# A change to a kernel

A Trainium2 kernel in Tile for eight cores. Each change is traced through the code before it is run; then its result is given, and at the end why.

## The inputs

From the reference program:

~~~python
kernel_name = 'mk_decoder_postln_d1_seqx_r8_dc769d'
~~~

The reference program's inputs, by name, type and shape, before any split over the cores:

~~~text
x: bfloat16 [2, 512, 128]
ctx_1024: bfloat16 [2, 32, 128]
L0_attn_ln1_w: bfloat16 [128]
L0_attn_ln1_b: bfloat16 [128]
L0_attn_q_w: bfloat16 [128, 128]
L0_attn_q_b: bfloat16 [128]
L0_attn_k_w: bfloat16 [128, 128]
L0_attn_k_b: bfloat16 [128]
L0_attn_v_w: bfloat16 [128, 128]
L0_attn_v_b: bfloat16 [128]
L0_attn_o_w: bfloat16 [128, 128]
L0_attn_o_b: bfloat16 [128]
L0_attn_ln2_w: bfloat16 [128]
L0_attn_ln2_b: bfloat16 [128]
L0_attn_fc_w: bfloat16 [512, 128]
L0_attn_fc_b: bfloat16 [512]
L0_attn_proj_w: bfloat16 [128, 512]
L0_attn_proj_b: bfloat16 [128]
L0_xattn_Wq: bfloat16 [128, 128]
L0_xattn_bq: bfloat16 [128]
L0_xattn_Wk: bfloat16 [128, 128]
L0_xattn_bk: bfloat16 [128]
L0_xattn_Wv: bfloat16 [128, 128]
L0_xattn_bv: bfloat16 [128]
L0_ffn_w_g: bfloat16 [128, 8]
L0_ffn_c_fc: bfloat16 [8, 128, 512]
L0_ffn_c_proj: bfloat16 [8, 512, 128]
~~~

## The kernel

This version passes the check below.

~~~python
from contextlib import ExitStack
import numpy as np
import ml_dtypes
import concourse.bass as bass
from concourse import mybir
BF = mybir.dt.bfloat16
F32 = mybir.dt.float32
ALU = mybir.AluOpType
ACT = mybir.ActivationFunctionType
AX = mybir.AxisListType
EPS = 1e-5
CAP = 320.0
ROOT = float(np.sqrt(128.0))
SCALE = 1.0 / ROOT
def input_shard_spec():
    return {
        "x": ("core_a", ("core_b", "hbm"), None),
        "ctx_1024": ("core_a", None, None),
    }
RFC, RO, RP, RBK, RBV, RVB, RONE = 0, 4, 5, 6, 7, 8, 32
def _consts():
    bf = ml_dtypes.bfloat16
    p = np.arange(128)
    h, d = p // 8, p % 8
    same_h = h[:, None] == h[None, :]
    picks = np.zeros((128, 2))
    picks[[RVB + 1, RONE], 0] = 1.0
    picks[[RVB + 2, RONE], 1] = 1.0
    first = np.concatenate([np.eye(128), d[:, None] == d[None, :], picks], axis=1)
    collect = np.stack([same_h & (d[None, :] == e) for e in range(8)], axis=1)
    token = 8 * (p % 16) + p // 16
    upper = token[:, None] < token[None, :]
    eight = np.broadcast_to(p[:, None] < 8, (128, 128))
    center = np.eye(128) - 1.0 / 128
    place = p[:, None] == token[None, :]
    second = np.concatenate([same_h, collect.reshape(128, 1024), center, upper, eight, place], axis=1)
    before = np.zeros((8, 128, 128))
    for r in range(8):
        before[r, :r, :] = 1.0
    as_bf = lambda a: np.ascontiguousarray(a.astype(np.float32).astype(bf))
    return as_bf(first), as_bf(second), as_bf(before.reshape(1024, 128))
def _split(v):
    high = float(np.float32(v).astype(ml_dtypes.bfloat16))
    return high, float(np.float32(v - high).astype(ml_dtypes.bfloat16))
def kernel(tc, ins, outs):
    with tc.manual_schedule():
        _body(tc, ins, outs)
def _body(tc, ins, outs):
    nc = tc.nc
    out = outs[0]
    first_np, second_np, before_np = _consts()
    c_first = nc.inline_tensor(first_np, name="c_first")
    c_second = nc.inline_tensor(second_np, name="c_second")
    c_before = nc.inline_tensor(before_np, name="c_before")
    groups = [list(range(8))]
    with (
        tc.sbuf_pool(name="w", bufs=1) as W,
        tc.sbuf_pool(name="s", bufs=1) as S,
        tc.tile_pool(name="ps", bufs=1, space=bass.MemoryType.PSUM) as P,
        ExitStack() as stack,
    ):
        def psum(bank, shape, dt=F32, name=None):
            return P.tile(shape, dt, name=name or f"ps{bank}", tag=f"b{bank}")
        nc.scalar.preload_act_table_set("natural_log_exp_and_others")
        ones = W.tile([128, 128], BF, name="ones")
        nc.vector.memset(ones[:], 1.0)
        junk = [psum(0, [128, 512], name="junk")]
        def warm(n, width=128):
            for _ in range(n):
                nc.tensor.matmul(junk[0][:, 512 - width : 512], lhsT=ones[:], rhs=ones[:, 0:1].to_broadcast([128, width]), start=True, stop=True)
        def load(name, shape, src, eng=None, dt=BF):
            t = W.tile(shape, dt, name=name)
            (eng or nc.sync).dma_start(out=t[:], in_=src)
            return t
        vb, kbias, qbias, rows, rows2 = (W.tile([128, 128], BF, name=n) for n in ("vb", "kbias", "qbias", "rows", "rows2"))
        nc.vector.memset(vb[:], 0.0)
        for t in (kbias, qbias):
            nc.vector.memset(t[:], 0.0)
            nc.vector.memset(t[RONE : RONE + 1, :], 1.0)
        nc.vector.memset(rows[:], 0.0)
        nc.vector.memset(rows2[:], 0.0)
        def row(tile, i, key, eng=None):
            (eng or nc.sync).dma_start(out=tile[i : i + 1, :], in_=ins[key][None, :])
        col = lambda k: ins[k][:].rearrange("(p o) -> p o", o=1)
        x_sb = load("x_sb", [128, 128], ins["x"][0, :, :])
        ln1, ln1b = W.tile([128, 1], BF, name="ln1"), W.tile([128, 1], BF, name="ln1b")
        nc.gpsimd.dma_start(out=ln1[:], in_=col("L0_attn_ln1_w"))
        first = load("first", [128, 258], c_first[:, :])
        wv = load("wv", [128, 128], ins["L0_attn_v_w"][:, :])
        nc.gpsimd.dma_start(out=ln1b[:], in_=col("L0_attn_ln1_b"))
        wk = load("wk", [128, 128], ins["L0_attn_k_w"][:, :])
        wq = load("wq", [128, 128], ins["L0_attn_q_w"][:, :], nc.gpsimd)
        row(vb, RVB, "L0_attn_v_b")
        row(kbias, RVB + 1, "L0_attn_k_b")
        row(qbias, RVB + 2, "L0_attn_q_b")
        prw = load("prw", [128, 4, 128], ins["L0_attn_proj_w"].rearrange("c (j f) -> c j f", j=4))
        second = load("second", [128, 1664], c_second[:, :])
        wo = load("wo", [128, 128], ins["L0_attn_o_w"][:, :])
        fcw = load("fcw", [128, 4, 128], ins["L0_attn_fc_w"].rearrange("(j f) c -> f j c", j=4))
        row(rows, RO, "L0_attn_o_b")
        nc.sync.dma_start(out=rows[RFC : RFC + 4, :], in_=ins["L0_attn_fc_b"][:].rearrange("(j f) -> j f", j=4))
        cfc, cpr = [], []
        def load_cfc(i):
            cfc.append(load(f"cfc{i}", [128, 2, 512], ins["L0_ffn_c_fc"][2 * i : 2 * i + 2, :, :].rearrange("e d f -> d e f")))
        ctx = load("ctx", [32, 128], ins["ctx_1024"][0, :, :])
        xwq = load("xwq", [128, 128], ins["L0_xattn_Wq"][:, :])
        xwk = load("xwk", [128, 128], ins["L0_xattn_Wk"][:, :])
        row(rows2, RBK, "L0_xattn_bk")
        for i in range(4):
            load_cfc(i)
        pid = nc.sync.partition_id()
        before = load("before", [128, 128], c_before[bass.ds(pid * 128, 128), :])
        for i in range(8):
            cpr.append(W.tile([128, 4, 128], BF, name=f"cpr{i}"))
        def load_cpr(i):
            nc.sync.dma_start(out=cpr[i][:], in_=ins["L0_ffn_c_proj"][i, :, :].rearrange("(j f) c -> f j c", j=4))
        for i in range(6):
            load_cpr(i)
        place = first[:, 0:128].rearrange("p (a b) -> p b a", b=8)
        ident, dmat = first[:, 0:128], first[:, 128:256]
        same_h = second[:, 0:128]
        collect = second[:, 128:1152].rearrange("p (e j) -> p e j", e=8)
        center, upper, eight, order = (second[:, 1152 + 128 * i : 1280 + 128 * i] for i in range(4))
        st = W.tile([128, 9], F32, name="st")
        nc.vector.memset(st[:, 6:8], 0.0)
        nc.vector.memset(st[:, 8:9], 128.0 * EPS)
        mhalf = W.tile([128, 1], F32, name="mhalf")
        nc.vector.memset(mhalf[:], -0.5)
        pexp = W.tile([128, 128], BF, name="pexp")
        nc.vector.memset(pexp[:], 0.0)
        epsc = W.tile([128, 2], BF, name="epsc")
        for i, v in enumerate(_split(np.sqrt(128.0 * EPS))):
            nc.vector.memset(epsc[:, i : i + 1], v)
        accx = S.tile([128, 129], F32, name="accx")
        nc.vector.memset(accx[:, 128:129], float(np.sqrt(128.0 * EPS)))
        asum = S.tile([128, 1], F32, name="asum")
        vx = W.tile([128, 146], BF, name="vx")
        nc.vector.memset(vx[:], 0.0)
        for i, v in enumerate(_split(np.sqrt(EPS))):
            nc.vector.memset(vx[0:32, (128, 137)[i] : (129, 138)[i]], v)
        allc = W.tile([128, 16], BF, name="allc")
        nc.vector.memset(allc[:], 0.0)
        def pick(i, n=128):
            return ident[:, i : i + 1].to_broadcast([128, n])
        def pick1(i):
            return first[:, 256 + i : 257 + i].to_broadcast([128, 128])
        def mm(out, lhsT, rhs, start=False, stop=False, **kw):
            nc.tensor.matmul(out, lhsT=lhsT, rhs=rhs, start=start, stop=stop, **kw)
        def stats(src, name):
            nc.vector.bn_stats(out=st[:, 0:6], in_=src)
            mv = S.tile([128, 2], F32, name=name + "_mv")
            nc.vector.bn_aggr(out=mv[:], in_=st[:])
            rs = S.tile([128, 1], BF, name=name + "_rs")
            ln = S.tile([128, 1], F32, name=name + "_ln")
            nc.scalar.activation(out=ln[:], in_=mv[:, 1:2], func=ACT.Ln)
            nc.scalar.activation(out=rs[:], in_=ln[:], func=ACT.Exp, scale=-0.5)
            return mv, rs
        scrap = S.tile([128, 1], F32, name="scrap")
        def halve(high, low, src, scale=1.0):
            nc.vector.tensor_scalar(out=high, in0=src, scalar1=scale, scalar2=None, op0=ALU.mult)
            nc.vector.scalar_tensor_tensor(out=low, in0=src, scalar=scale, in1=high, op0=ALU.mult, op1=ALU.subtract)
        def meet(src):
            nc.vector.tensor_copy(scrap[:], src)
        every = W.tile([128, 1024], BF, name="every")
        cc = stack.enter_context(tc.collective(replica_groups=groups, shared_outs=[allc[:], every[:]], sems=3))
        warm(9, 256)
        warm(3)
        spread = W.tile([128, 8, 128], BF, name="spread")
        nc.gpsimd.tensor_copy(
            spread[:].rearrange("p e (h d) -> p e h d", d=8),
            ident.rearrange("p (h e o) -> p e h o", e=8, o=1).to_broadcast([128, 8, 16, 8]),
        )
        ln2 = W.tile([128, 2], BF, name="ln2")
        xwv = load("xwv", [128, 128], ins["L0_xattn_Wv"][:, :], nc.gpsimd)
        ob = load("ob", [128, 1], col("L0_attn_o_b"), nc.gpsimd)
        row(rows2, RBV, "L0_xattn_bv", nc.gpsimd)
        nc.gpsimd.dma_start(out=ln2[:, 0:1], in_=col("L0_attn_ln2_w"))
        nc.gpsimd.dma_start(out=ln2[:, 1:2], in_=col("L0_attn_ln2_b"))
        row(rows2, RP, "L0_attn_proj_b", nc.gpsimd)
        pb = load("pb", [128, 1], col("L0_attn_proj_b"), nc.gpsimd)
        bq = load("bq", [128, 1], col("L0_xattn_bq"), nc.gpsimd)
        wg = load("wg", [128, 8], ins["L0_ffn_w_g"][:, :], nc.gpsimd)
        mv1, rs1 = stats(x_sb[:], "ln1")
        nmean = S.tile([128, 1], BF, name="nmean")
        nc.vector.tensor_scalar(out=nmean[:], in0=mv1[:, 0:1], scalar1=-1.0, scalar2=None, op0=ALU.mult)
        wtp = [psum(b, [128, 128], BF) for b in (6, 5, 0)]
        wT = [W.tile([128, 128], BF, name=f"wT{j}") for j in range(3)]
        tp, rsb1 = psum(1, [128, 128]), psum(4, [128, 128])
        mm(tp[:], x_sb[:], place, start=True)
        mm(tp[:], nmean[:].to_broadcast([128, 128]), place, stop=True)
        nc.tensor.transpose(wtp[0][:], wv[:], ident)
        mm(rsb1[:], rs1[:].to_broadcast([128, 128]), place, start=True, stop=True)
        nc.tensor.transpose(wtp[1][:], wk[:], ident)
        for j in (0, 1):
            nc.scalar.copy(wT[j][:], wtp[j][:])
        ln1w = W.tile([128, 1], F32, name="ln1w")
        nc.vector.tensor_copy(ln1w[:], ln1[:, 0:1])
        xw = S.tile([128, 128], F32, name="xw")
        nc.vector.tensor_scalar(out=xw[:], in0=tp[:], scalar1=ln1w[:], scalar2=None, op0=ALU.mult)
        xnT = S.tile([128, 128], BF, name="xnT")
        meet(rsb1[:, 0:1])
        nc.vector.tensor_tensor(out=xnT[:], in0=rsb1[:], in1=xw[:], op=ALU.mult)
        v_ps, kb, qb = (psum(b, [128, 128]) for b in (2, 7, 6))
        def bias(out, t, p):
            mm(out[:], t[:], p, start=True)
        def shift(out, j):
            mm(out[:], wT[j][:], ln1b[:].to_broadcast([128, 128]))
        def project(out, j):
            mm(out[:], wT[j][:], xnT[:], stop=True)
        warm(1)
        bias(v_ps, vb, pick(RVB))
        shift(v_ps, 0)
        nc.tensor.transpose(wtp[2][:], wq[:], ident)
        nc.scalar.copy(wT[2][:], wtp[2][:])
        bias(kb, kbias, pick1(0))
        project(v_ps, 0)
        shift(kb, 1)
        project(kb, 1)
        bias(qb, qbias, pick1(1))
        shift(qb, 2)
        project(qb, 2)
        vT = S.tile([128, 128], BF, name="vT")
        nc.vector.tensor_copy(vT[:], v_ps[:])
        vra, vrb, vrc = psum(4, [128, 2, 128]), psum(2, [128, 2, 128]), psum(5, [128, 4, 128])
        for e in range(4):
            mm((vra, vrb)[e // 2][:, e % 2, :], spread[:, e, :], vT[:], start=True, stop=True)
        for e in range(4, 8):
            mm(vrc[:, e - 4, :], spread[:, e, :], vT[:], start=True, stop=True)
        def exponential(y1, name):
            ex = S.tile([128, 128], F32, name=name + "_ex")
            nc.scalar.activation(out=ex[:], in_=y1[:], func=ACT.Exp, bias=-1.0)
            return ex
        def feature(ex, y1, name):
            f = S.tile([128, 1, 128], BF, name=name)
            nc.vector.scalar_tensor_tensor(out=f[:, 0, :], in0=ex[:], scalar=1.0, in1=y1[:], op0=ALU.min, op1=ALU.max)
            return f
        def product(out, a, f):
            nc.vector.tensor_tensor(out=out, in0=a, in1=f[:].to_broadcast([128, 2, 128]), op=ALU.mult)
        fk = feature(exponential(kb, "fk"), kb, "fk")
        vs = S.tile([128, 6, 128], BF, name="vs")
        meet(vra[:, 1, 0:1])
        pr = S.tile([128, 8, 128], BF, name="pr")
        product(pr[:, 0:2, :], vra[:], fk)
        ks = psum(3, [128, 128])
        mm(ks[:], dmat, fk[:, 0, :], start=True, stop=True)
        xtp = psum(0, [128, 128], BF)
        nc.tensor.transpose(xtp[:], x_sb[:], place)
        xT = W.tile([128, 128], BF, name="xT")
        exq = exponential(qb, "fq")
        nc.scalar.copy(vs[:, 0:2, :], vrb[:])
        nc.scalar.copy(vs[:, 2:4, :], vrc[:, 0:2, :])
        nc.scalar.copy(vs[:, 4:6, :], vrc[:, 2:4, :])
        nc.scalar.copy(xT[:], xtp[:])
        fq = feature(exq, qb, "fq")
        product(pr[:, 2:4, :], vs[:, 0:2, :], fk)
        product(pr[:, 4:6, :], vs[:, 2:4, :], fk)
        product(pr[:, 6:8, :], vs[:, 4:6, :], fk)
        rd = S.tile([128, 128], BF, name="rd")
        nc.vector.tensor_tensor(out=rd[:], in0=ks[:], in1=fq[:, 0, :], op=ALU.mult)
        kv = [psum(b, [128, 2, 128]) for b in (7, 2, 6, 4)]
        ptp = psum(5, [128, 4, 128])
        for g in range(4):
            mm(kv[g][:], dmat, pr[:, 2 * g : 2 * g + 2, :], start=True, stop=True)
        den = psum(1, [128, 128])
        mm(den[:], same_h, rd[:], start=True, stop=True)
        ftp = psum(0, [128, 4, 128], BF)
        x1c, y1c = psum(3, [128, 129]), psum(6, [128, 129])
        y1 = y1c[:, 0:128]
        for i in range(2):
            mm(x1c[:, 128:129], ident, epsc[:, i : i + 1], start=(i == 0), skip_group_check=True)
        mm(x1c[:, 0:128], xT[:], center, skip_group_check=True)
        for j in range(4):
            mm(ptp[:, j, :], prw[:, j, :], center, start=True, stop=True)
        at = psum(2, [128, 128])
        def gather_heads(a, b):
            for e in range(a, b):
                mm(at[:], collect[:, e, :], rr[:, e, :], start=(e == 0), stop=(e == 7))
        kvs = S.tile([128, 6, 128], BF, name="kvs")
        for g in range(1, 4):
            nc.scalar.copy(kvs[:, 2 * g - 2 : 2 * g, :], kv[g][:])
        lden = S.tile([128, 128], F32, name="lden")
        nc.scalar.activation(out=lden[:], in_=den[:], func=ACT.Ln)
        rden = S.tile([128, 128], F32, name="rden")
        nc.scalar.activation(out=rden[:], in_=lden[:], func=ACT.Exp, scale=-1.0)
        rr = S.tile([128, 8, 128], BF, name="rr")
        product(rr[:, 0:2, :], kv[0][:], fq)
        for g in range(1, 4):
            product(rr[:, 2 * g : 2 * g + 2, :], kvs[:, 2 * g - 2 : 2 * g, :], fq)
        gather_heads(0, 2)
        wo2 = psum(7, [128, 128])
        mm(wo2[:], wo[:], center, start=True, stop=True)
        gather_heads(2, 8)
        mm(x1c[:, 0:128], ob[:].to_broadcast([128, 128]), center, skip_group_check=True)
        for j in range(4):
            nc.tensor.transpose(ftp[:, j, :], fcw[:, j, :], ident)
        woT = W.tile([128, 128], BF, name="woT")
        nc.scalar.copy(woT[:], wo2[:])
        x1cT, y1T = psum(4, [128, 128]), psum(7, [128, 128])
        mm(x1cT[:], center, xT[:], start=True)
        mm(x1cT[:], center, ob[:].to_broadcast([128, 128]))
        meet(rden[:, 0:1])
        atT = S.tile([128, 128], BF, name="atT")
        nc.vector.tensor_tensor(out=atT[:], in0=at[:], in1=rden[:], op=ALU.mult)
        prT = W.tile([128, 4, 128], BF, name="prT")
        nc.scalar.copy(prT[:], ptp[:])
        fcT = W.tile([128, 4, 128], BF, name="fcT")
        nc.vector.tensor_copy(fcT[:], ftp[:])
        hp = [psum(1, [128, 2, 128]), None]
        def hp_bias(h):
            for j in range(2):
                mm(hp[h][:, j, :], rows[:], pick(RFC + 2 * h + j), start=(j == 0), skip_group_check=True)
        hp_bias(0)
        hp[1] = psum(2, [128, 2, 128])
        mm(x1c[:, 0:128], atT[:], woT[:], stop=True, skip_group_check=True)
        mm(x1cT[:], woT[:], atT[:], stop=True)
        for i in range(2):
            mm(y1c[:, 128:129], ident, epsc[:, i : i + 1], start=(i == 0), skip_group_check=True)
        for i in range(2):
            mm(y1, xT[:], center, skip_group_check=True)
            mm(y1T[:], x_sb[:], order, start=(i == 0))
        mm(y1, atT[:], woT[:], skip_group_check=True)
        mm(y1T[:], woT[:], atT[:])
        ln2w = W.tile([128, 1], F32, name="ln2w")
        nc.gpsimd.tensor_copy(ln2w[:], ln2[:, 0:1])
        x1w = S.tile([128, 128], F32, name="x1w")
        nc.vector.tensor_scalar(out=x1w[:], in0=x1cT[:], scalar1=ln2w[:], scalar2=None, op0=ALU.mult)
        x1q = S.tile([128, 129], BF, name="x1q")
        ssq2 = S.tile([128, 1], F32, name="ssq2")
        nc.scalar.activation(out=x1q[:], in_=x1c[:], func=ACT.Square, accum_out=ssq2[:])
        ln2s = S.tile([128, 1], F32, name="ln2s")
        nc.scalar.activation(out=ln2s[:], in_=ssq2[:], func=ACT.Ln, scale=1.0 / 128)
        rs2 = S.tile([128, 1], BF, name="rs2")
        nc.scalar.activation(out=rs2[:], in_=ln2s[:], func=ACT.Exp, scale=-0.5)
        nc.scalar.preload_act_table_set("gelu_and_others")
        hp_bias(1)
        for j in range(4):
            mm(hp[j // 2][:, j % 2, :], fcT[:, j, :], ln2[:, 1:2].to_broadcast([128, 128]), skip_group_check=True)
        ctp = psum(3, [128, 32], BF)
        nc.tensor.transpose(ctp[:], ctx[:], ident[0:32, 0:32])
        ctxT = W.tile([128, 32], BF, name="ctxT")
        nc.vector.tensor_copy(ctxT[:], ctp[:])
        rsb2 = psum(4, [128, 128])
        mm(rsb2[:], rs2[:].to_broadcast([128, 128]), ident, start=True, stop=True)
        side = psum(5, [128, 512], name="side")
        mm(side[:, 0:128], xwq[:], center, start=True, stop=True)
        for c, i, t in ((ob, RO, rows), (pb, RP, rows2)):
            mm(y1, c[:].to_broadcast([128, 128]), center, skip_group_check=True)
            mm(y1T[:], t[:], pick(i))
        kvp = psum(3, [128, 2, 32])
        for i, (w, b) in enumerate(((xwk, RBK), (xwv, RBV))):
            mm(kvp[:, i, :], w[:], ctxT[:], start=True)
            mm(kvp[:, i, :], rows2[:], pick(b, 32), stop=True)
        xn2T = S.tile([128, 128], BF, name="xn2T")
        nc.vector.tensor_tensor(out=xn2T[:], in0=rsb2[:], in1=x1w[:], op=ALU.mult)
        wqc = W.tile([128, 128], BF, name="wqc")
        nc.vector.tensor_copy(wqc[:], side[:, 0:128])
        kvT = W.tile([128, 2, 32], BF, name="kvT")
        nc.vector.tensor_copy(kvT[:], kvp[:])
        junk[0] = psum(0, [128, 512], name="junk")
        hT = S.tile([128, 4, 128], BF, name="hT")
        for h in range(2):
            for j in range(2):
                mm(hp[h][:, j, :], fcT[:, 2 * h + j, :], xn2T[:], stop=(j == 1), skip_group_check=True)
            nc.scalar.activation(out=hT[:, 2 * h : 2 * h + 2, :], in_=hp[h][:], func=ACT.Gelu)
        mm(side[:, 192:224], wqc[:], kvT[:, 0, :], start=True, stop=True)
        mm(side[:, 224:256], bq[:].to_broadcast([128, 128]), kvT[:, 0, :], start=True, stop=True)
        mm(side[0:32, 256:384], kvT[:, 1, :], center, start=True, stop=True)
        warm(1)
        gm = W.tile([128, 32], BF, name="gm")
        brep = W.tile([128, 32], F32, name="brep")
        nc.vector.tensor_copy(gm[:], side[:, 192:224])
        nc.vector.tensor_scalar(out=brep[:], in0=side[:, 224:256], scalar1=SCALE, scalar2=None, op0=ALU.mult)
        nc.vector.tensor_scalar(out=vx[0:32, 0:128], in0=side[0:32, 256:384], scalar1=1.0 / ROOT, scalar2=None, op0=ALU.mult)
        warm(1)
        for h in (0, 2):
            for j in (h, h + 1):
                mm(y1, hT[:, j, :], prT[:, j, :], stop=(j == 3), skip_group_check=True)
            for j in (h, h + 1):
                mm(y1T[:], prT[:, j, :], hT[:, j, :], stop=(j == 3))
        y1q = S.tile([128, 129], BF, name="y1q")
        ssqa = S.tile([128, 1], F32, name="ssqa")
        nc.scalar.activation(out=y1q[:], in_=y1c[:], func=ACT.Square, accum_out=ssqa[:])
        nc.scalar.preload_act_table_set("natural_log_exp_and_others")
        rsa = S.tile([128, 1], F32, name="rsa")
        nc.gpsimd.tensor_tensor(out=rsa[:], in0=ssqa[:], in1=mhalf[:], op=ALU.pow)
        y1Ts = S.tile([128, 128], BF, name="y1Ts")
        nc.vector.tensor_copy(y1Ts[:], y1T[:])
        warm(1)
        wgp = psum(4, [128, 24])
        mm(wgp[:, 0:8], center, wg[:], start=True, stop=True)
        wgs = W.tile([128, 2, 8], BF, name="wgs")
        halve(wgs[:, 0, :], wgs[:, 1, :], wgp[:, 0:8])
        sc = psum(2, [128, 32])
        mm(sc[:], y1Ts[:], gm[:], start=True, stop=True)
        warm(3)
        for i in range(2):
            mm(wgp[:, 8:16], y1Ts[:], wgs[:, i, :], start=(i == 0), stop=(i == 1))
        for i in range(2):
            mm(wgp[0:32, 16:24], kvT[:, 1, :], wgs[:, i, :], start=(i == 0), stop=(i == 1))
        sb = S.tile([128, 32], F32, name="sb")
        nc.vector.scalar_tensor_tensor(out=sb[:], in0=sc[:, 0:32], scalar=rsa[:, 0:1], in1=brep[:], op0=ALU.mult, op1=ALU.add)
        nmx = S.tile([128, 1], F32, name="nmx")
        nc.vector.tensor_reduce(out=nmx[:], in_=sb[:], axis=AX.X, op=ALU.max, negate=True)
        z = S.tile([128, 128], F32, name="z")
        nc.vector.tensor_scalar(out=z[:], in0=y1, scalar1=rsa[:, 0:1], scalar2=None, op0=ALU.mult)
        zg = S.tile([128, 8], F32, name="zg")
        nc.vector.tensor_scalar(out=zg[:], in0=wgp[:, 8:16], scalar1=rsa[:, 0:1], scalar2=None, op0=ALU.mult)
        halve(vx[0:32, 129:137], vx[0:32, 138:146], wgp[0:32, 16:24], 1.0 / ROOT)
        ssum = S.tile([128, 1], F32, name="ssum")
        nc.scalar.activation(out=pexp[:, 0:32], in_=sb[:], func=ACT.Exp, bias=nmx[:], accum_out=ssum[:])
        zh = S.tile([128, 128], BF, name="zh")
        nc.vector.tensor_scalar(out=zh[:], in0=z[:], scalar1=ssum[:, 0:1], scalar2=None, op0=ALU.mult)
        warm(13)
        tpb = psum(2, [128, 128], BF)
        nc.tensor.transpose(tpb[:], pexp[:], ident)
        pT = S.tile([128, 128], BF, name="pT")
        nc.vector.tensor_copy(pT[:], tpb[:])
        zl = S.tile([128, 128], F32, name="zl")
        nc.vector.scalar_tensor_tensor(out=zl[:], in0=z[:], scalar=ssum[:, 0:1], in1=zh[:], op0=ALU.mult, op1=ALU.subtract)
        av, avT, lgp = psum(4, [128, 129]), psum(7, [128, 128]), psum(3, [128, 8])
        warm(2)
        mm(av[:, 0:128], ident, zh[:], start=True, skip_group_check=True)
        mm(avT[:], zh[:], ident, start=True)
        mm(av[:], pT[:], vx[:, 0:129], skip_group_check=True)
        mm(av[:, 128:129], pT[:], vx[:, 137:138], stop=True, skip_group_check=True)
        for i in (129, 138):
            mm(lgp[:], pT[:], vx[:, i : i + 8], start=(i == 129), stop=(i == 138))
        mm(avT[:], vx[:, 0:128], pT[:], stop=True)
        sq = S.tile([128, 129], BF, name="sq")
        ssq = S.tile([128, 1], F32, name="ssq")
        nc.scalar.activation(out=sq[:], in_=av[:], func=ACT.Square, accum_out=ssq[:])
        rsh = S.tile([128, 1], BF, name="rsh")
        nc.gpsimd.tensor_tensor(out=rsh[:], in0=ssq[:], in1=mhalf[:], op=ALU.pow)
        nc.scalar.preload_act_table_set("gelu_and_others")
        rsb = S.tile([128, 1], F32, name="rsb")
        nc.gpsimd.tensor_tensor(out=rsb[:], in0=ssq[:], in1=mhalf[:], op=ALU.pow)
        y2T = S.tile([128, 128], BF, name="y2T")
        lg = S.tile([128, 1, 8], F32, name="lg")
        nc.vector.scalar_tensor_tensor(out=lg[:, 0, :], in0=zg[:], scalar=ssum[:, 0:1], in1=lgp[:], op0=ALU.mult, op1=ALU.add)
        nc.vector.tensor_copy(y2T[:], avT[:])
        m8 = S.tile([128, 8, 1], F32, name="m8")
        nc.vector.max(out=m8[:, :, 0], in_=lg[:, 0, :])
        msk = S.tile([128, 2, 8], BF, name="msk")
        nc.vector.tensor_tensor(out=msk[:], in0=lg[:].to_broadcast([128, 2, 8]), in1=m8[:, 0:2, :].to_broadcast([128, 2, 8]), op=ALU.is_equal)
        mskf = msk[:].rearrange("p a b -> p (a b)")
        dm = S.tile([128, 1], F32, name="dm")
        nc.vector.tensor_tensor(out=dm[:], in0=m8[:, 0, :], in1=m8[:, 1, :], op=ALU.subtract)
        rsf = psum(2, [128, 128])
        warm(11)
        mm(rsf[:], rsh[:].to_broadcast([128, 128]), ident, start=True, stop=True)
        cnt = psum(1, [128, 16])
        mm(cnt[:], ones[:], mskf, start=True, stop=True)
        uT = S.tile([128, 128], BF, name="uT")
        nc.vector.scalar_tensor_tensor(out=uT[:], in0=rsf[:], scalar=ROOT, in1=y2T[:], op0=ALU.mult, op1=ALU.mult)
        cnts = S.tile([1, 16], BF, name="cnts")
        nc.vector.tensor_copy(cnts[:], cnt[0:1, :])
        for t in cpr[6:]:
            nc.vector.memset(t[0:1, 0, 0:1], 0.0)
        dl = S.tile([128, 1], F32, name="dl")
        nc.vector.tensor_tensor(out=dl[:], in0=dm[:], in1=rsb[:], op=ALU.mult)
        th = S.tile([128, 1], F32, name="th")
        nc.scalar.activation(out=th[:], in_=dl[:], func=ACT.Tanh, scale=0.5 * ROOT)
        h2 = [None] * 8
        def up(e):
            h2[e] = S.tile([128, 4, 128], BF, name=f"h2_{e}")
            n = 2 if e in (0, 7) else 1
            for i in range(n):
                part = range(4 // n * i, 4 // n * (i + 1))
                t = psum((5, 6, 3, 4)[e % 4] if i == 0 else (7 if e == 0 else 5), [128, len(part), 128])
                for j in part:
                    mm(t[:, j - part[0], :], cfc[e // 2][:, e % 2, 128 * j : 128 * j + 128], uT[:], start=True, stop=True)
                nc.scalar.activation(out=h2[e][:, part[0] : part[-1] + 1, :], in_=t[:], func=ACT.Gelu)
        ye = [None] * 8
        def down(e):
            ye[e] = psum((1, 2, 7, 0)[e % 4], [128, 128])
            for j in range(4):
                mm(ye[e][:], h2[e][:, j, :], cpr[e][:, j, :], start=(j == 0), stop=(j == 3))
        rk = psum(0, [128, 16])
        mm(rk[:], upper, mskf, start=True)
        inc = cc.remote_dma_broadcast_einops(allc[0:8, :], cnts[:], remote_sem=cc.sems[0], repeat="R p f -> S (R p) f")
        cc.wait_inc(cc.sems[0], inc, acquire=[allc[:]])
        for i in (6, 7):
            load_cpr(i)
        for e in range(4):
            up(e)
        u = S.tile([128, 128], F32, name="u")
        y2 = S.tile([128, 128], F32, name="y2")
        nc.vector.tensor_tensor(out=y2[:], in0=av[:, 0:128], in1=zl[:], op=ALU.add)
        nc.vector.tensor_scalar(out=u[:], in0=y2[:], scalar1=rsb[:, 0:1], scalar2=ROOT, op0=ALU.mult, op1=ALU.mult)
        pp = S.tile([128, 2, 1], F32, name="pp")
        nc.vector.tensor_scalar(out=pp[:, 0, :], in0=th[:], scalar1=0.5, scalar2=0.5, op0=ALU.mult, op1=ALU.add)
        nc.vector.tensor_scalar(out=pp[:, 1, :], in0=th[:], scalar1=-0.5, scalar2=0.5, op0=ALU.mult, op1=ALU.add)
        wp = S.tile([128, 2, 8], F32, name="wp")
        nc.vector.tensor_tensor(out=wp[:], in0=msk[:], in1=pp[:].to_broadcast([128, 2, 8]), op=ALU.mult)
        acc = u
        def combine(e):
            nonlocal acc
            nacc = accx if e == 7 else S.tile([128, 128], F32, name=f"acc{e}")
            meet(ye[e][:, 0:1])
            nc.vector.scalar_tensor_tensor(
                out=nacc[:, 0:128], in0=ye[e][:], scalar=we[:, e : e + 1], in1=acc[:], op0=ALU.mult, op1=ALU.add,
                accum_out=asum[:] if e == 7 else None,
            )
            acc = nacc
        mm(rk[:], before[:], allc[:])
        mm(rk[:, 8:16], eight, allc[:, 0:8], stop=True)
        down(0)
        up(4)
        wkp = S.tile([128, 16], F32, name="wkp")
        nc.vector.scalar_tensor_tensor(out=wkp[:], in0=rk[:], scalar=CAP, in1=wp[:].rearrange("p a b -> p (a b)"), op0=ALU.is_lt, op1=ALU.mult)
        we = S.tile([128, 8], F32, name="we")
        nc.vector.tensor_tensor(out=we[:], in0=wkp[:, 0:8], in1=wkp[:, 8:16], op=ALU.add)
        combine(0)
        down(1)
        combine(1)
        up(5)
        down(2)
        combine(2)
        up(6)
        down(3)
        combine(3)
        down(4)
        combine(4)
        up(7)
        nc.scalar.preload_act_table_set("abs_reciprocal_sqrt_and_small")
        for e in range(5, 8):
            down(e)
            combine(e)
        sqc = S.tile([128, 129], F32, name="sqc")
        ssqc = S.tile([128, 1], F32, name="ssqc")
        nc.vector.scalar_tensor_tensor(out=sqc[:], in0=accx[:], scalar=1.0, in1=accx[:], op0=ALU.mult, op1=ALU.mult, accum_out=ssqc[:])
        sq1 = S.tile([128, 1], F32, name="sq1")
        nc.gpsimd.tensor_tensor(out=sq1[:], in0=asum[:], in1=asum[:], op=ALU.mult)
        ac = S.tile([128, 128], F32, name="ac")
        nc.vector.tensor_scalar(out=ac[:], in0=accx[:, 0:128], scalar1=128.0, scalar2=asum[:, 0:1], op0=ALU.mult, op1=ALU.subtract)
        rsc = S.tile([128, 1], F32, name="rsc")
        nc.scalar.activation(out=rsc[:], in_=sq1[:], func=ACT.Abs_reciprocal_sqrt, scale=-1.0 / 128, bias=ssqc[:])
        fin = S.tile([128, 128], BF, name="fin")
        nc.vector.tensor_scalar(out=fin[:], in0=ac[:], scalar1=rsc[:, 0:1], scalar2=1.0 / ROOT, op0=ALU.mult, op1=ALU.mult)
        for h in range(2):
            half = every[:, 512 * h : 512 * h + 512]
            inc = cc.remote_dma_broadcast_einops(half, fin[64 * h : 64 * h + 64, :], remote_sem=cc.sems[1 + h], repeat="R (b a) f -> S (R a) (b f)", sizes=dict(b=4))
            cc.wait_inc(cc.sems[1 + h], inc, acquire=[half])
            nc.sync.dma_start(out=out.rearrange("b (p k) c -> (b p) (k c)", k=8)[:, 512 * h : 512 * h + 512], in_=half)
~~~

## The check

Each version is built for the chip and then run in the instruction-level simulator with its race detector on. The run must end, and the outputs must be finite and agree with the reference within bounds. A version can fail by a data race, a semaphore race, a deadlock, NaN or inf, wrong values, a read of memory that it has not written, or a refusal by the build. The simulator fills memory that was never written with NaN and refuses most reads of bytes that still belong to an earlier tile. Tile gives a tile its slot at its first write; tiles of one tag take their slots in the order in which the code first writes them, while other ready work may be reordered; a deadlock over slots is found when the kernel is built. The race detector takes semaphore waits and drains, with what follows from them, as order. Queue order serves between TensorE's matmuls and transposes, except in the row-tile case below; on another engine it does not order a compute instruction's write after an earlier compute instruction's read, whatever the distance. It also counts as data races, when nothing orders them, two engines on one PSUM bank and 32-partition quadrant, reads included; two matmuls from different row tiles of one tiling mode into one bank and quadrant; and two Pool instructions in which different Q7 cores both read or both write the same 16 partitions, the cores being counted from each operand's start partition. A wait on an engine's compute instruction covers its earlier compute instructions. Most reads of SBUF or PSUM bytes last written under another tensor's name are refused, padding included.

## Change 1, to the kernel above

~~~diff
--- before.py
+++ after.py
@@ -379,7 +379,7 @@
                 mm(y1T[:], prT[:, j, :], hT[:, j, :], stop=(j == 3))
         y1q = S.tile([128, 129], BF, name="y1q")
         ssqa = S.tile([128, 1], F32, name="ssqa")
-        nc.scalar.activation(out=y1q[:], in_=y1c[:], func=ACT.Square, accum_out=ssqa[:])
+        nc.vector.scalar_tensor_tensor(out=y1q[:], in0=y1c[:], scalar=1.0, in1=y1c[:], op0=ALU.mult, op1=ALU.mult, accum_out=ssqa[:])
         nc.scalar.preload_act_table_set("natural_log_exp_and_others")
         rsa = S.tile([128, 1], F32, name="rsa")
         nc.gpsimd.tensor_tensor(out=rsa[:], in0=ssqa[:], in1=mhalf[:], op=ALU.pow)
~~~

### Trace

1. The diff has one hunk. It moves the squaring of `y1c` with its row sum from ScalarE (`nc.scalar.activation(... ACT.Square, accum_out=ssqa[:])`) to VectorE (`nc.vector.scalar_tensor_tensor(out=y1q[:], in0=y1c[:], scalar=1.0, in1=y1c[:], ...)`). Buffers touched are `y1c` ([128, 129] fp32, PSUM tag `b6`), `y1q` ([128, 129] BF in SBUF) and `ssqa` ([128, 1] F32 in SBUF). No tag, semaphore or index changes.

2. Writers of `y1c`. `y1c` is `psum(6, [128, 129])`. Column 128 is written by two `epsc` matmuls, the first with `start=(i == 0)`. Columns 0:128 come from `xT`/`center` twice, `atT`/`woT`, the `ob` and `pb` broadcasts, and the four `hT`/`prT` products, the last with `stop=(j == 3)`. All 129 columns are written under this name before the read, so no unwritten bytes are read. At 129 × 4 = 516 bytes the tile fits one bank.

3. Does the formula keep its meaning? The op is (in0 × 1.0) × in1 = y1c², with the sum over 129 columns going to `ssqa`. The later line `nc.vector.scalar_tensor_tensor(out=sqc[:], in0=accx[:], scalar=1.0, in1=accx[:], ..., accum_out=ssqc[:])` has the same form, so the ops and the accumulator output are a usable combination. Mathematically the sum matches the old Square, up to rounding.

4. Are the operands legal for VectorE? In the `sqc` line both inputs are `accx`, an `S.tile`, hence SBUF. In the new line `in0` and `in1` are both `y1c`, and `y1c` is in PSUM. The Trainium skill's PSUM page states that a VectorE instruction may take at most one tensor input from PSUM, and that on trn2 a second one is read as zeros without an error. The scalar 1.0 is an immediate and plays no part. The two inputs being the same address is not among the exemptions that page gives, which are pointer scalars and the `MATCH_VALUE_LOAD` pairs.

5. Do other VectorE lines read two PSUM tensors? `feature` takes `ex` (SBUF) and `y1` (PSUM). `product` takes `vra` or `kv[0]` (PSUM) with `fk`/`fq` (SBUF). `rd` takes `ks` with `fq`. `atT` takes `at` with `rden`. `xn2T` takes `rsb2` with `x1w`. `sb` takes `sc` with `brep`. `uT` takes `rsf` with `y2T`. `y2` takes `av` with `zl`. `combine` takes `ye[e]` with `acc`. Each pairs one PSUM tensor with one SBUF tensor, so the new line is the only one with two.

6. What follows if the build lets it through? Under the zero reading, each product is y1c × 0 = 0, so `ssqa` = 0. Then `rsa` = pow(0, -0.5) = inf. `sb` is `sc` × `rsa` + `brep`, so it becomes inf or NaN, and the softmax carries that on. That route would surface as E. If instead the build checks the operand rule, the kernel never runs.

7. Ordering on the bank. The earlier reader was ScalarE and is now VectorE. Next on VectorE come `y1Ts` (bank 7, `y1T`) and later `z`, which reads `y1` in bank 6. The ScalarE access to this bank is gone and nothing new overlaps it on another engine: the next use of tag `b6` is `up(1)`, whose tile is released only after the readers of `y1c`. `ssqa` is written by VectorE and read by `nc.gpsimd.tensor_tensor(out=rsa[:], ...)`, a dependency on a named tile, for which Tile makes the semaphore. No race is found here.

8. The activation tables. `preload_act_table_set("natural_log_exp_and_others")` now follows the Gelu activations directly. The only ScalarE function after it in this stretch is Exp for `pexp`, which that set holds. This place closes.

9. Weighing. Data, shapes, ordering and tables hold. The one fault is the operand pair `in0=y1c[:]`, `in1=y1c[:]`, both PSUM, which the hardware does not allow and which is certain on every schedule. It is a static property of the instruction, visible from its two operands, so a refusal at build would be met first. Failing a build check, inf through `rsa` would come next. The forecast is a refusal by the build.

Verdict before the run: the build refuses it (chance of passing: 9 in 100).

### Result

The version was refused by the build.

~~~text
AssertionError: scalar_tensor_tensor: in0 and in1 cannot both be in PSUM; an instruction reads at most one non-scalar input from PSUM (copy one to SBUF first)
~~~

## Trying a fix

Step 4 already found this fault: the `in0` and `in1` that the message says cannot both be in PSUM are the two `y1c[:]` operands of the changed `scalar_tensor_tensor`. A repair must supply the row from SBUF while the squaring stays on VectorE.

~~~diff
--- before.py
+++ after.py
@@ -380,5 +380,7 @@
         y1q = S.tile([128, 129], BF, name="y1q")
         ssqa = S.tile([128, 1], F32, name="ssqa")
-        nc.vector.scalar_tensor_tensor(out=y1q[:], in0=y1c[:], scalar=1.0, in1=y1c[:], op0=ALU.mult, op1=ALU.mult, accum_out=ssqa[:])
+        y1cs = S.tile([128, 129], F32, name="y1cs")
+        nc.vector.tensor_copy(y1cs[:], y1c[:])
+        nc.vector.scalar_tensor_tensor(out=y1q[:], in0=y1cs[:], scalar=1.0, in1=y1cs[:], op0=ALU.mult, op1=ALU.mult, accum_out=ssqa[:])
         nc.scalar.preload_act_table_set("natural_log_exp_and_others")
         rsa = S.tile([128, 1], F32, name="rsa")
~~~

The copy has one PSUM input and the squaring has none, the same form as the `sqc` line. All 129 columns of `y1c` are written before the copy, and fp32 keeps their values. `y1cs` adds 516 bytes per partition under a name of its own, and Tile orders copy, squaring and the Pool read of `ssqa`. The small risk left is a bf16 `out` beside `accum_out`, or rounding near a routing tie. Chance of passing: 93 in 100.

The patched version passed the check.

The run confirms that the copy cures the fault: `scalar_tensor_tensor` now reads `y1cs` twice from SBUF, and a bf16 `out` beside `accum_out` passed too. It was not run on a chip. The squaring stays on VectorE, at the price of one more instruction and 516 bytes per partition. "A repair must supply the row from SBUF" is too wide: the rule asks it of one input only, so `in0` could stay `y1c[:]`.

## Why change 1 failed

The deciding rule is on operand placement alone, so no order of events matters. The Trainium skill's PSUM page gives it for VectorE, and naming the same tensor twice is no exemption. Before the change the ScalarE `activation` with `ACT.Square` took `y1c` as its one tensor input, so a second PSUM input did not exist. The form of `sqc` is accepted because `accx` is an `S.tile`.

On a chip. The build refuses this version, so no program exists and nothing reaches a chip.

The trace in hindsight. The forecast of a refusal was right. Step 4 decided it, by placing both inputs in PSUM and going through the exemptions. Step 5 concluded rightly that no other VectorE line pairs two PSUM tensors, though its list leaves out the lines for `xnT`, `halve`, `lg` and `wkp`, each of which pairs one PSUM tensor with one in SBUF.

Step 8 is false where it says "The only ScalarE function after it in this stretch is Exp for `pexp`". Before the next table preload there is also `nc.scalar.activation(out=sq[:], in_=av[:], func=ACT.Square, accum_out=ssq[:])`, so there are two functions.

Step 6 guessed at a build that accepts the line; its route through `rsa` to inf was not run. The result settles the doubt left in steps 6 and 9, whether the build checks the operands: it does. The patched version passed, so this refusal hid no second fault that the check can see.

To carry over. In a VectorE instruction with two tensor inputs, at most one may lie in PSUM, even if both are the same tile; a pointer scalar does not count, nor do the inputs of the `MATCH_VALUE_LOAD` pairs. Check this in particular when a one-input ScalarE instruction on a PSUM tile is rewritten as a two-input VectorE one. A like line on SBUF tiles does not vouch for it.
